# A change to a kernel

A Trainium2 kernel in raw Bass for eight cores. Each change is traced through the code before it is run; then its result is given, and at the end why.

## The inputs

From the reference program:

~~~python
kernel_name = 'mk_seq_postln_d1_jaxref_1024_7baab9'
~~~

The reference program's inputs, by name, type and shape, before any split over the cores:

~~~text
L0_attn_hidden_states: float32 [16, 2048, 1024]
L0_attn_Wq: float32 [1024, 1024]
L0_attn_Wk: float32 [1024, 1024]
L0_attn_Wv: float32 [1024, 2048]
L0_attn_Wg: float32 [1024, 2048]
L0_attn_Wgk1: float32 [1024, 16]
L0_attn_Wgk2: float32 [16, 1024]
L0_attn_bgk2: float32 [1024]
L0_attn_g_norm_w: float32 [512]
L0_attn_Wo: float32 [2048, 1024]
L0_ffn_W_fc: float32 [4096, 1024]
L0_ffn_b_fc: float32 [4096]
L0_ffn_A_fc: float32 [16, 1024]
L0_ffn_B_fc: float32 [4096, 16]
L0_ffn_W_proj: float32 [1024, 4096]
L0_ffn_b_proj: float32 [1024]
L0_ffn_A_proj: float32 [16, 4096]
L0_ffn_B_proj: float32 [1024, 16]
~~~

## The kernel

This version passes the check below. Parts that the changes do not touch are left out, as marked.

~~~python
import contextlib
import math
import numpy as np
import concourse.bass as bass
import concourse.mybir as mybir
from concourse.bass_utils import run_bass_kernel_spmd
F32 = mybir.dt.float32
BF16 = mybir.dt.bfloat16
AF = mybir.ActivationFunctionType
ALU = mybir.AluOpType
AX = mybir.AxisListType
D = 1024
FF = 4096
NT = 8
NTOK = NT * 512
NS = 16 * NT
EPS = 1e-5
MAGIC = 12582912.0
C_NLN16, C_MAGIC, C_NH, C_GNW = 0, 1, 2, 3
# ... lines 20 to 22 left out
C_EL = 28
C_AM = 92
# ... lines 25 to 32 stand in the diff
pe_t1 pe_gk pe_v pe_g pe_kt pe_o pe_kv pe_ot pe_qk pe_lo pe_wo pe_x1t pe_fc pe_pp pe_pj
ve_t1 ve_b ve_scm ve_kt ve_st ve_ogt ve_og ve_q ve_am ve_scl ve_mg ve_ms
ve_wo ve_bn ve_ag ve_xb ve_xt ve_pj ve_b2 ve_a2 ve_y
ac_v ac_g ac_e ac_l ac_eq ac_ss ac_pc ac_mg ac_h ac_xt
# ... lines 37 to 52 left out
T1_AT = {16 * t - 5: t for t in range(1, NT)}
GK_AT = {0: 2, 4: 3}
QK_AT = {2: 1, 6: 2, 10: 3}
for _t in range(1, NT):
    for _h in range(4):
        GK_AT[16 * _t - 4 + _h] = 4 * _t + _h
        QK_AT[16 * _t - 3 + _h] = 4 * _t + _h
P_AMP, P_WO, P_BF, P_BP, P_QF, P_QP, P_END = 32, 64, 80, 84, 85, 117, 149
# ... lines 61 to 73 stand in the diff
def quant_before(g):
    return sum(1 for p in range(P_QF, P_END) if STEP_OF[p] < g)
def qk_before(g):
    return 1 + sum(1 for a in QK_AT if a < g)
def used(p):
    if p < P_WO:
        return "ve_am", p + 1
    if p < P_QF:
        return "ac_pc", p - P_WO + 1
    return "ve_mg", 2 * (p - P_QF + 1)
def stores(p):
    return sum(1 for i in range(p % 2, p + 1, 2) if P_WO <= i < P_BF or i >= P_QF)
def build_program():
    nc = bass.Bass("TRN2", target_bir_lowering=False)
    w = {}
    for name, shape in [
        ("xT", [128, NT * 4096]), ("xin", [NTOK, D]),
        ("Wq", [128, 8192]), ("Wk", [128, 8192]), ("Wv", [128, 16384]), ("Wg", [128, 16384]),
        ("Wgk1", [128, 128]), ("Wgk2", [16, D]), ("bgk2", [1, D]), ("gnw", [128, 4]), ("Wo", [2 * D, D]),
        ("WfcT", [128, 32768]), ("bfc", [128, 32]), ("Afc", [16, D]), ("BfcT", [16, FF]),
        ("WpjT", [128, 32768]), ("bpj", [128, D]), ("Apj", [16, FF]), ("BpjT", [16, D]),
        ("kfc", [128, 3]),
    ]:
        w[name] = nc.dram_tensor(name, shape, F32, kind="ExternalInput").ap()
    kb = nc.dram_tensor("kb", [128, 768], BF16, kind="ExternalInput").ap()
    kone = nc.dram_tensor("kone", [1, 512], BF16, kind="ExternalInput").ap()
    yout = nc.dram_tensor("y", [NTOK, D], F32, kind="ExternalOutput").ap()
    def scratch(name, shape, dt=BF16):
        return nc.dram_tensor(name, shape, dt, kind="Internal").ap()
# ... lines 103 to 108 left out
    wov = w["Wo"].rearrange("(k p) c -> p k c", p=128)
    es = contextlib.ExitStack()
    with es:
        def S_(name, shape, dt=BF16):
            return es.enter_context(nc.sbuf_tensor(name, shape, dt))
# ... lines 114 to 116 left out
        mskT = S_("mskT", [128, 128])
# ... lines 118 to 121 left out
        def col(i, n=1):
            return cols[:, i:i + n]
        def f32(a, n):
            return mem[:, a:a + 2 * n].bitcast(F32)
# ... lines 126 to 132 left out
        xT = [mem[:, 16384 + i * 4096:16384 + (i + 1) * 4096] for i in range(2)]
# ... lines 134 to 137 left out
        gs = [mem[:, 31232 + i * 512:31232 + (i + 1) * 512] for i in range(4)]
        og = [mem[:, 33280 + i * 512:33280 + (i + 1) * 512] for i in range(3)]
# ... lines 140 to 146 stand in the diff
        wo, wfc = wts[:, 0:16384], wts[:, 16384:49152]
        og2 = mem[:, 0:8192]
# ... lines 149 to 152 left out
        bpj = f32(53248, 1024)
        R = [es.enter_context(nc.psum_tensor("r%d" % i, [128, 512], F32)) for i in range(4)]
        O = [es.enter_context(nc.psum_tensor("o%d" % i, [128, 512], F32)) for i in range(2)]
        psc = es.enter_context(nc.psum_tensor("psc", [128, 512], F32))
        pt = es.enter_context(nc.psum_tensor("pt", [128, 1024], BF16))
        PB = [R[2], R[3], O[0], O[1]]
# ... lines 159 to 163 left out
        def x1b(j):
            return og2[:, j * 2048:j * 2048 + 1024]
# ... lines 166 to 200 stand in the diff
                elif P_QF <= p < P_QP:
                    dst = wfc_s[:, (p - P_QF) * 1024:(p - P_QF + 1) * 1024]
                elif p >= P_QP:
                    dst = wpj_s[:, (p - P_QP) * 1024:(p - P_QP + 1) * 1024]
                else:
                    return
                sem, val = used(p)
                e.wait_ge(s[sem], val)
                e.dma_start(out=dst, in_=qb[p % 2]).then_inc(s["qs%d" % (p % 2)], 16)
# ... lines 210 to 216 left out
                            in_=xv[:, 4 * t + j, :]).then_inc(s["x2_%d%d" % (t % 2, j)], 16)
            def load_ring(m):
# ... lines 219 to 230 stand in the diff
                        e.dma_start(out=row[0:1, 0:128], in_=col(C_T1),
                                    allow_slow_non_contiguous=True).then_inc(s["sc_dma"], 16)
                    if g == STEP_OF[p0] + 2:
                        e.wait_ge(s["ve_scl"], 8 * key + 4)
                        e.dma_start(out=col(C_T2), in_=row[0:1, 0:128],
                                    allow_slow_non_contiguous=True).then_inc(s["sc_dma"], 16)
# ... lines 237 to 241 left out
                if g == 116:
                    e.wait_ge(s["pe_qk"], 128)
                    for i in range(2):
                        e.wait_ge(s["qs%d" % i], 16 * stores(P_BF - 2 + i))
                    e.dma_start(out=wo, in_=wo_s[:, :]).then_inc(s["wo_l"], 16)
                if g == 118:
                    e.wait_ge(s["ve_q"], 128)
                    for i in range(4):
                        e.wait_ge(s["so%d" % i], 16 * 4)
                    load_og(0)
            e.wait_ge(s["pe_o"], NS)
# ... lines 253 to 258 stand in the diff
            for i in range(8):
                e.dma_start(out=wfc[:, i * 4096:(i + 1) * 4096],
                            in_=wfc_s[:, i * 4096:(i + 1) * 4096]).then_inc(s["wf%d" % i], 16)
            e.wait_ge(s["pe_lo"], 128)
# ... lines 263 to 286 left out
                for j in range(4):
                    e.wait_ge(s["ys_%d%d" % (i, j)], 16 * (NT // 2))
# ... lines 289 to 295 stand in the diff
                e.dma_start(out=wq[:, h * 2048:(h + 1) * 2048],
                            in_=w["Wq"][:, h * 2048:(h + 1) * 2048]).then_inc(s["wqk%d" % h], 16)
# ... lines 298 to 303 left out
            e.dma_start(out=lor[0:16, 0:1024], in_=w["Afc"][:, :]).then_inc(s["lorl"], 16)
            e.dma_start(out=lor[32:48, 0:4096], in_=w["Apj"][:, :]).then_inc(s["lorl"], 16)
            def state_k(g):
                t, c, h = tch(g)
                e.wait_ge(s["ve_q"], 16 * t + 4 * h + 4)
                if g >= 2:
                    e.wait_ge(s["pe_kt"], g - 1)
                for oo in range(2):
                    o = 2 * h + oo
                    ce = C_EL + (t % 2) * 32 + o * 4 + c
                    kk = e.tensor_scalar(out=ks[g % 2][:, oo * 128:(oo + 1) * 128],
# ... lines 315 to 321 stand in the diff
                    state_k(g + 1)
                if g >= 1:
# ... lines 324 to 327 left out
                    e.tensor_scalar(out=col(C_SSQ + u % 4), in0=col(C_SSQ + u % 4), scalar1=EPS, op0=ALU.add,
                                    scalar2=None).then_inc(s["gp_ms"], 1)
                    e.wait_ge(s["gp_ms"], u + 1)
                    e.tensor_tensor(out=col(C_R + u % 4), in0=col(C_SSQ + u % 4), in1=col(C_NH),
                                    op=ALU.pow).then_inc(s["gp_r"], 1)
                if g % 16 == 1 and g // 16 + 1 < NT:
# ... lines 334 to 337 left out
                    e.dma_start(out=xT[t % 2], in_=w["xT"][:, t * 4096:(t + 1) * 4096]
                                ).then_inc(s["xt%d" % (t % 2)], 16)
            def rstd(n, c0, ag, tmp, done):
                e.wait_ge(s[ag], n)
                e.tensor_scalar(out=lnc[:, c0 + 13:c0 + 14], in0=lnc[:, c0 + 13:c0 + 14], scalar1=EPS, op0=ALU.add,
                                scalar2=None).then_inc(s[tmp], 1)
                e.wait_ge(s[tmp], n)
                e.tensor_tensor(out=lnc[:, c0 + 14:c0 + 15], in0=lnc[:, c0 + 13:c0 + 14], in1=col(C_NH),
                                op=ALU.pow).then_inc(s[done], 1)
            def ln1(t):
# ... lines 348 to 350 left out
                for j in range(4):
# ... lines 352 to 355 left out
                    e.tensor_scalar(out=xj, in0=xj, scalar1=lnc[:, 15 * j + 12:15 * j + 13], op0=ALU.subtract,
                                    scalar2=lnc[:, 15 * j + 14:15 * j + 15], op1=ALU.mult).then_inc(s["gp_xn"], 1)
                    if n == 0:
                        e.wait_ge(s["bpj_l"], 16)
                    e.wait_ge(s["gp_xn"], n + 1)
                    e.tensor_tensor(out=xj, in0=xj, in1=bpj, op=ALU.add).then_inc(s["gp_x1"], 1)
            ln1(0)
            for t in range(NT):
                if t + 1 < NT:
                    ln1(t + 1)
                for j in range(4):
# ... lines 367 to 394 stand in the diff
            gate(1, 0)
# ... lines 396 to 419 stand in the diff
                        e.wait_ge(s["wv%d" % h], 16)
                    for k in range(8):
                        mm = e.matmul(out=R[0][:], lhsT=x0[:, k * 512 + c * 128:k * 512 + (c + 1) * 128],
# ... lines 423 to 432 stand in the diff
                        e.wait_ge(s["wg_%d" % h], 16)
                    for k in range(8):
                        mm = e.matmul(out=R[1][:], lhsT=x0[:, k * 512 + c * 128:k * 512 + (c + 1) * 128],
# ... lines 436 to 456 stand in the diff
                    for d in range(2):
                        b = (2 * h + d) * 512 + c * 128
                        e.matmul(out=psc[:, 0:128], lhsT=ki[:, b:b + 128],
                                 rhs=qg[:, b:b + 128], start=(d == 0), stop=(d == 1))
                    e.wait_ge(s["gp_ks"], g + 1)
                    for d in range(2):
# ... lines 463 to 468 stand in the diff
                    if u >= 2:
                        e.wait_ge(s["ve_og"], u - 1)
                    if prev is not None:
                        e.wait_ge(s["ve_st"], 2 * prev + 2)
# ... lines 473 to 478 left out
                    e.wait_ge(s["ac_v"], u + 1)
                    e.matmul(out=O[u % 2][:], lhsT=scm[u % 4], rhs=vt[u % 3], start=(prev is None),
# ... lines 481 to 498 stand in the diff
                        e.wait_ge(s["ve_ogt"], z)
                    for b in range(4):
                        mm = e.transpose(out=pt[:, b * 128:(b + 1) * 128],
                                         in_=og[z % 3][:, b * 128:(b + 1) * 128], identity=ident[:])
                    mm.then_inc(s["pe_ot"], 1)
                if g in QK_AT:
# ... lines 505 to 546 stand in the diff
                    if i >= 2:
                        e.wait_ge(s["ve_wo"], 8 * t + i - 1)
                    elif t == 0:
                        e.wait_ge(s["ve_mg"], 127 + i)
                        e.wait_ge(s["ac_v" if i == 0 else "ac_g"], NS)
                    else:
                        e.wait_ge(s["ac_h"], 32 * (t - 1) + 31 + i)
                    if t == 0 and i == 0:
                        e.wait_ge(s["wo_l"], 16)
                    if dh == 0:
                        e.wait_ge(s["og2_%d" % j], 16 * (t + 1))
                    for k in range(16):
                        mm = e.matmul(out=R[i % 2][:], lhsT=og2[:, j * 2048 + k * 128:j * 2048 + (k + 1) * 128],
                                      rhs=wo[:, k * 1024 + dh * 512:k * 1024 + (dh + 1) * 512],
                                      start=(k == 0), stop=(k == 15))
                    mm.then_inc(s["pe_wo"], 1)
            def x1_t(t):
                e.wait_ge(s["ve_xb"], 4 * t + 4)
                if t == 0:
                    e.wait_ge(s["ve_ogt"], NS)
                    e.wait_ge(s["ve_kt"], NS)
                for k in range(8):
# ... lines 569 to 571 left out
                    for j in range(4):
                        mm = e.transpose(out=pxt[k % 2][:, j * 128:(j + 1) * 128],
                                         in_=x1b(j)[:, k * 128:(k + 1) * 128], identity=ident[:])
                    mm.then_inc(s["pe_x1t"], 1)
            def proj(t, dh):
                for k in range(32):
                    m = 16 * t + 8 * dh + k // 4
                    if k % 4 == 0:
                        e.wait_ge(s["pr%d" % (m % 4)], 16 * (m // 4 + 1))
                    for j in range(4):
                        if k == 0:
                            if t == 0 and dh == 0:
                                if j < 2:
                                    e.wait_ge(s["ve_st"], 2 * NS - 1 + j)
                                else:
                                    e.wait_ge(s["ve_og"], NS - 3 + j)
                            else:
                                e.wait_ge(s["ve_pj"], 8 * t + 4 * dh - 3 + j)
                        if dh == 0 and j == 0:
                            e.wait_ge(s["ac_h"], 32 * t + k + 1)
                        mm = e.matmul(out=PB[j][:], lhsT=h1[:, k * 512 + j * 128:k * 512 + (j + 1) * 128],
                                      rhs=ring[m % 4][:, (k % 4) * 512:(k % 4 + 1) * 512],
                                      start=(k == 0), stop=(k == 31))
                        if k == 31 and j < 3:
                            mm.then_inc(s["pe_pj"], 1)
                    if k % 4 == 3:
                        mm.then_inc(s["pe_pp"], 1)
            out_proj(0)
            x1_t(0)
            for t in range(NT):
                for o in range(32):
# ... lines 603 to 611 left out
                    for k in range(8):
                        mm = e.matmul(out=R[o % 2][:], lhsT=wfc[:, o * 1024 + k * 128:o * 1024 + (k + 1) * 128],
                                      rhs=x1T[:, k * 512:(k + 1) * 512], start=(k == 0), stop=(k == 7))
                    mm.then_inc(s["pe_fc"], 1)
# ... lines 616 to 618 left out
                if t + 1 < NT:
                    x1_t(t + 1)
# ... lines 621 to 627 stand in the diff
                    if q >= 1:
                        e.wait_ge(s["ve_b"], 2 * q - 1 + oo)
                    e.activation(out=sp[oo], in_=R[2 + oo][:], func=AF.Exp, scale=-1.0).then_inc(s["ac_e"], 1)
                for oo in range(2):
                    e.wait_ge(s["ac_e"], 2 * q + oo + 1)
                    e.activation(out=sp[oo], in_=sp[oo], func=AF.Ln, bias=1.0).then_inc(s["ac_l"], 1)
            def gate_out(q):
                for oo in range(2):
                    o = 2 * (q % 4) + oo
                    ce = C_EL + (q // 4 % 2) * 32 + o * 4
                    i = 2 * (q % 2) + oo
                    e.wait_ge(s["ve_b"], 2 * q + oo + 1)
                    if q >= 2:
                        e.wait_ge(s["ve_q"], 4 * q - 4)
                    if q >= 8:
                        e.wait_ge(s["ve_st"], 2 * (16 * (q // 4 - 1) - 4 + q % 4) + 2)
                    e.activation(out=eq[i], in_=bb[oo], func=AF.Exp, scale=-1.0 / 16.0, bias=col(C_NLN16)
                                 ).then_inc(s["ac_eq"], 1)
# ... lines 646 to 655 stand in the diff
                    e.wait_ge(s["pe_v"], g + 1)
# ... lines 657 to 668 stand in the diff
                        e.wait_ge(s["ac_ss"], u)
                    if u >= 4:
# ... lines 671 to 698 stand in the diff
                    e.wait_ge(s["ve_st"], 2 * NS)
                for k in range(1, 8, 2):
                    e.wait_ge(s["pe_x1t"], 8 * t + k + 1)
                    e.activation(out=x1T[:, k * 512:(k + 1) * 512], in_=pxt[1], func=AF.Copy,
                                 bias=0.0).then_inc(s["ac_xt"], 1)
# ... lines 704 to 706 left out
            for i in range(2):
                e.wait_ge(s["qs%d" % i], 16 * stores(P_END - 2 + i))
            for t in range(NT):
                for o in range(32):
                    e.wait_ge(s["pe_fc"], 32 * t + o + 1)
                    e.activation(out=h1[:, o * 512:(o + 1) * 512], in_=R[o % 2][:], func=AF.Gelu,
                                 scale=col(C_SF), bias=col(C_BFC + o)).then_inc(s["ac_h"], 1)
                if t + 1 < NT:
# ... lines 715 to 721 stand in the diff
                    e.wait_ge(s["pe_gk"], 8 * t)
                e.tensor_copy(out=t1a[0:16, :], in_=R[2][0:16, :]).then_inc(s["ve_t1"], 1)
            def scan(q):
                for oo in range(2):
                    e.wait_ge(s["ac_l"], 2 * q + oo + 1)
                    if q >= 1:
# ... lines 728 to 736 stand in the diff
                        last = 4 * (q % 4) + 3 if q < 8 else 16 * (q // 4) - 4 + q % 4
                        e.wait_ge(s["pe_o"], last + 1)
# ... lines 739 to 745 stand in the diff
                crcp, cs, cr2 = (C_RCPF, C_SF, C_R2F) if key == 0 else (C_RCPP, C_SP, C_R2P)
                if step == 0:
                    e.wait_ge(s["ve_am"], 32 * (key + 1))
                    e.tensor_reduce(out=col(C_T1), in_=col(C_AM + 32 * key, 32), op=ALU.max,
                                    axis=AX.X).then_inc(s["ve_scl"], 1)
                elif step == 2:
                    e.wait_ge(s["sc_dma"], 32 * key + 16)
                    e.tensor_reduce(out=cols[0:1, C_T0:C_T0 + 1], in_=row[0:1, 0:128], op=ALU.max,
                                    axis=AX.X).then_inc(s["ve_scl"], 1)
                    e.wait_ge(s["ve_scl"], v0 + 2)
                    e.memset(row[0:1, 0:128], 1.0).then_inc(s["ve_scl"], 1)
                    e.wait_ge(s["ve_scl"], v0 + 3)
                    e.tensor_scalar(out=row[0:1, 0:128], in0=row[0:1, 0:128], scalar1=cols[0:1, C_T0:C_T0 + 1],
                                    op0=ALU.mult, scalar2=None).then_inc(s["ve_scl"], 1)
                elif step == 4:
                    e.wait_ge(s["sc_dma"], 32 * key + 32)
                    e.tensor_scalar(out=col(cs), in0=col(C_T2), scalar1=1.0 / 127.0, op0=ALU.mult,
                                    scalar2=None).then_inc(s["ve_scl"], 1)
                    e.reciprocal(out=col(C_T0), in_=col(C_T2)).then_inc(s["ve_scl"], 1)
                    e.wait_ge(s["ve_scl"], v0 + 6)
                    e.tensor_scalar(out=col(crcp), in0=col(C_T0), scalar1=127.0, op0=ALU.mult,
                                    scalar2=None).then_inc(s["ve_scl"], 1)
# ... lines 768 to 777 stand in the diff
                    t1_out(T1_AT[g])
                if g < NS:
# ... lines 780 to 782 left out
                        e.wait_ge(s["pe_o"], g - 3)
                    e.tensor_mul(scm[g % 4], psc[:, 0:128], mskT[:]).then_inc(s["ve_scm"], 1)
# ... lines 785 to 791 stand in the diff
                    prev = before(u)
                    for d in range(2):
# ... lines 794 to 796 left out
                        if prev is None:
                            e.tensor_copy(out=sl, in_=R[2 + d][:]).then_inc(s["ve_st"], 1)
                        else:
# ... lines 800 to 805 stand in the diff
                        e.wait_ge(s["so%d" % (z % 4)], 16 * (z // 4))
                    e.tensor_copy(out=ogT[z % 4], in_=pt[:, 0:512]).then_inc(s["ve_ogt"], 1)
                if 0 <= u < NS:
                    e.wait_ge(s["gp_r"], u + 1)
                    if u >= 3:
                        e.wait_ge(s["pe_ot"], u - 2)
# ... lines 812 to 836 stand in the diff
            def norm(n, src, c0, bn, ag):
                for hf in range(2):
                    e.bn_stats(out=lnc[:, c0 + 6 * hf:c0 + 6 * hf + 6],
                               in_=src[:, hf * 512:(hf + 1) * 512]).then_inc(s[bn], 1)
                e.wait_ge(s[bn], 2 * n + 2)
                e.bn_aggr(out=lnc[:, c0 + 12:c0 + 14], in_=lnc[:, c0:c0 + 12]).then_inc(s[ag], 1)
            def ln1(t):
                def to_bf(j):
                    n = 4 * t + j
                    e.wait_ge(s["gp_rs"], n + 1)
                    e.tensor_scalar(out=x1b(j), in0=xr[t % 2][:, j * 1024:(j + 1) * 1024],
                                    scalar1=lnc[:, 15 * j + 12:15 * j + 13], op0=ALU.subtract,
                                    scalar2=lnc[:, 15 * j + 14:15 * j + 15], op1=ALU.mult).then_inc(s["ve_xb"], 1)
                for j in range(4):
                    n = 4 * t + j
                    xj = xr[t % 2][:, j * 1024:(j + 1) * 1024]
                    sem, val = xs(t, j)
                    e.wait_ge(s[sem], val)
                    for dh in range(2):
                        e.wait_ge(s["pe_wo"], 8 * t + 2 * j + dh + 1)
                        e.tensor_tensor(out=xj[:, dh * 512:(dh + 1) * 512], in0=R[dh][:],
                                        in1=xj[:, dh * 512:(dh + 1) * 512], op=ALU.add).then_inc(s["ve_wo"], 1)
# ... lines 859 to 869 left out
            def add_proj(t, dh):
                for j in range(4):
                    xj = xr[t % 2][:, j * 1024 + dh * 512:j * 1024 + (dh + 1) * 512]
                    if j < 3:
                        e.wait_ge(s["pe_pj"], 6 * t + 3 * dh + j + 1)
                    else:
                        e.wait_ge(s["pe_pp"], 16 * t + 8 * dh + 8)
                    e.wait_ge(s["gp_x1"], 4 * t + j + 1)
                    e.scalar_tensor_tensor(out=xj, in0=PB[j][:], scalar=col(C_SP), op0=ALU.mult, in1=xj,
                                           op1=ALU.add).then_inc(s["ve_pj"], 1)
            def ln2(t):
                def finish(j):
# ... lines 882 to 884 left out
                    e.tensor_scalar(out=xj, in0=xj, scalar1=lnc[:, 60 + 15 * j + 12:60 + 15 * j + 13],
                                    op0=ALU.subtract, scalar2=lnc[:, 60 + 15 * j + 14:60 + 15 * j + 15],
# ... lines 887 to 907 left out
def host_constants():
    import ml_dtypes
    bf = ml_dtypes.bfloat16
    kb = np.zeros((128, 768), dtype=bf)
    kb[:, 0:128] = np.eye(128, dtype=np.float32).astype(bf)
    jj, ii = np.meshgrid(np.arange(128), np.arange(128), indexing="ij")
    kb[:, 128:256] = np.where(jj <= ii, np.float32(1.0), 0.0).astype(bf)
    kb[:, 256:768] = np.where(np.arange(512) % 128 == 0, np.float32(0.0), 1.0).astype(bf)[None, :]
    kone = np.ones((1, 512), dtype=bf)
    kfc = np.zeros((128, 3), dtype=np.float32)
    kfc[:, 0] = -math.log(16.0)
    kfc[:, 1] = MAGIC
    kfc[:, 2] = -0.5
    return kb, kone, kfc
def blocks(a, n):
    return np.ascontiguousarray(a.reshape(8, 128, a.shape[1] // n, n).transpose(1, 2, 0, 3)).reshape(128, -1)
def kernel(**inputs):
    kb, kone, kfc = host_constants()
# ... lines 926 to 928 left out
    common = {
# ... lines 930 to 935 left out
        "WfcT": blocks(np.ascontiguousarray(v["L0_ffn_W_fc"].T), 128),
        "bfc": np.ascontiguousarray(v["L0_ffn_b_fc"].reshape(32, 128).T),
        "Afc": np.ascontiguousarray(v["L0_ffn_A_fc"]), "BfcT": np.ascontiguousarray(v["L0_ffn_B_fc"].T),
        "WpjT": np.ascontiguousarray(
            v["L0_ffn_W_proj"].T.reshape(32, 128, 2, 512).transpose(1, 2, 0, 3)).reshape(128, -1),
        "bpj": np.ascontiguousarray(np.broadcast_to(v["L0_ffn_b_proj"].reshape(1, D), (128, D))),
        "Apj": np.ascontiguousarray(v["L0_ffn_A_proj"]), "BpjT": np.ascontiguousarray(v["L0_ffn_B_proj"].T),
        "kb": kb, "kone": kone, "kfc": kfc,
    }
    in_maps = []
    for core in range(8):
# ... lines 947 to 949 left out
        m["xT"] = np.ascontiguousarray(xc.reshape(NT, 512, 8, 128).transpose(3, 0, 2, 1)).reshape(128, -1)
        in_maps.append(m)
    res = run_bass_kernel_spmd(nc, in_maps, core_ids=list(range(8)))
    out = np.concatenate([res.results[c]["y"].reshape(2, 2048, D) for c in range(8)], axis=0)
    return out.astype(np.float32)
~~~

## The check

Each version is built for the chip and then run in the instruction-level simulator with its race detector on. The run must end, and the outputs must be finite and agree with the reference within bounds. A version can fail by a data race, a semaphore race, a deadlock, NaN or inf, wrong values, a read of memory that it has not written, or a refusal by the build. The simulator fills memory that was never written with NaN and refuses most reads of bytes that still belong to an earlier tile. The race detector takes semaphore waits and drains, with what follows from them, as order. Queue order serves between TensorE's matmuls and transposes, except in the row-tile case below; on another engine it does not order a compute instruction's write after an earlier compute instruction's read, whatever the distance. It also counts as data races, when nothing orders them, two engines on one PSUM bank and 32-partition quadrant, reads included; two matmuls from different row tiles of one tiling mode into one bank and quadrant; and two Pool instructions in which different Q7 cores both read or both write the same 16 partitions, the cores being counted from each operand's start partition. A wait on an engine's compute instruction covers its earlier compute instructions. Most reads of SBUF or PSUM bytes last written under another tensor's name are refused, padding included.

## Change 1, to the kernel above

~~~diff
--- before.py
+++ after.py
@@ -25,8 +25,8 @@
 C_BFC = 156
 N_COLS = 188
 SEMS = """
-const wg1 wg2 lorl xt0 xt1 wqk0 wqk1 wqk2 wqk3 wv0 wv1 wv2 wv3 wg_0 wg_1 wg_2 wg_3
-ql0 ql1 qs0 qs1 so0 so1 so2 so3 sc_dma wo_l bpj_l
+const one wg1 wg2 lorl xta0 xta1 xt0 xt1 wqk0 wqk1 wqk2 wqk3 wv0 wv1 wv2 wv3 wg_0 wg_1 wg_2 wg_3
+ql0 ql1 ql2 qs0 qs1 so0 so1 so2 so3 sc_dma wo_l bpj_l
 wf0 wf1 wf2 wf3 wf4 wf5 wf6 wf7 og2_0 og2_1 og2_2 og2_3
 x2_00 x2_01 x2_02 x2_03 x2_10 x2_11 x2_12 x2_13 ys_00 ys_01 ys_02 ys_03 ys_10 ys_11 ys_12 ys_13
 pr0 pr1 pr2 pr3
@@ -61,13 +61,13 @@
 def piece_steps():
     out = {g: [] for g in range(NS + 2)}
     p = 0
-    for g in range(15, NS):
-        n = 1 + (1 if g >= 16 and g % 16 >= 12 else 0) + (1 if 16 <= g < 48 and g % 16 >= 12 else 0)
-        for _ in range(n):
-            if p < P_END:
+    for g in range(10, NS):
+        top = P_QF if g < NS // 2 else P_END
+        for _ in range(3 if g < NS // 2 and g % 16 >= 12 else 1):
+            if p < top:
                 out[g].append(p)
                 p += 1
-    assert p == P_END
+    assert p == P_END and out[NS // 2] == [P_QF]
     return out
 PIECES = piece_steps()
 STEP_OF = {p: g for g in PIECES for p in PIECES[g]}
@@ -140,7 +140,7 @@
         ogT = [mem[:, 34816 + i * 512:34816 + (i + 1) * 512] for i in range(4)]
         scm = [mem[:, 36864 + i * 128:36864 + (i + 1) * 128] for i in range(4)]
         junk = mem[:, 37376:37888]
-        wst = [f32(37888 + i * 2048, 1024) for i in range(2)]
+        wst = [f32(37888, 1024), f32(39936, 1024), f32(53248, 1024)]
         qb = [mem[:, 41984 + i * 1024:41984 + (i + 1) * 1024] for i in range(2)]
         lor = mem[:, 44032:49152]
         wgk2, t1a, msk0 = mem[:, 49152:50176], mem[:, 50176:50688], mem[:, 50688:51200]
@@ -166,35 +166,34 @@
         block = es.enter_context(nc.Block())
         @block.sync
         def _(e):
+            e.dma_start(out=t1a[16:17, :], in_=kone[:, :]).then_inc(s["one"], 16)
+            e.dma_start(out=col(C_NLN16, 3), in_=w["kfc"][:, :]).then_inc(s["const"], 16)
+            e.dma_start(out=msk0, in_=kb[:, 256:768]).then_inc(s["const"], 16)
+            e.dma_start(out=mskT[:], in_=kb[:, 128:256]).then_inc(s["const"], 16)
             e.dma_start(out=ident[:], in_=kb[:, 0:128]).then_inc(s["const"], 16)
-            e.dma_start(out=mskT[:], in_=kb[:, 128:256]).then_inc(s["const"], 16)
-            e.dma_start(out=msk0, in_=kb[:, 256:768]).then_inc(s["const"], 16)
-            e.dma_start(out=col(C_NLN16, 3), in_=w["kfc"][:, :]).then_inc(s["const"], 16)
             e.dma_start(out=col(C_GNW, 4), in_=w["gnw"][:, :]).then_inc(s["const"], 16)
             e.dma_start(out=col(C_BFC, 32), in_=w["bfc"][:, :]).then_inc(s["const"], 16)
-            e.dma_start(out=t1a[16:17, :], in_=kone[:, :]).then_inc(s["const"], 16)
-            e.dma_start(out=bpj, in_=w["bpj"][:, :]).then_inc(s["bpj_l"], 16)
             def load_piece(p):
                 if p >= P_END:
                     return
-                if p >= 2:
-                    sem, val = used(p - 2)
+                if p >= 3:
+                    sem, val = used(p - 3)
                     e.wait_ge(s[sem], val)
                 if p < P_AMP:
-                    dst, src = wst[p % 2], w["WfcT"][:, p * 1024:(p + 1) * 1024]
+                    dst, src = wst[p % 3], w["WfcT"][:, p * 1024:(p + 1) * 1024]
                 elif p < P_WO:
-                    dst, src = wst[p % 2], w["WpjT"][:, (p - P_AMP) * 1024:(p - P_AMP + 1) * 1024]
+                    dst, src = wst[p % 3], w["WpjT"][:, (p - P_AMP) * 1024:(p - P_AMP + 1) * 1024]
                 elif p < P_BF:
-                    dst, src = wst[p % 2], wov[:, p - P_WO, :]
+                    dst, src = wst[p % 3], wov[:, p - P_WO, :]
                 elif p < P_BP:
-                    dst, src = wst[p % 2][0:16, :], w["BfcT"][:, (p - P_BF) * 1024:(p - P_BF + 1) * 1024]
+                    dst, src = wst[p % 3][0:16, :], w["BfcT"][:, (p - P_BF) * 1024:(p - P_BF + 1) * 1024]
                 elif p < P_QF:
-                    dst, src = wst[p % 2][32:48, :], w["BpjT"][:, :]
+                    dst, src = wst[p % 3][32:48, :], w["BpjT"][:, :]
                 elif p < P_QP:
-                    dst, src = wst[p % 2], w["WfcT"][:, (p - P_QF) * 1024:(p - P_QF + 1) * 1024]
+                    dst, src = wst[p % 3], w["WfcT"][:, (p - P_QF) * 1024:(p - P_QF + 1) * 1024]
                 else:
-                    dst, src = wst[p % 2], w["WpjT"][:, (p - P_QP) * 1024:(p - P_QP + 1) * 1024]
-                e.dma_start(out=dst, in_=src).then_inc(s["ql%d" % (p % 2)], 16)
+                    dst, src = wst[p % 3], w["WpjT"][:, (p - P_QP) * 1024:(p - P_QP + 1) * 1024]
+                e.dma_start(out=dst, in_=src).then_inc(s["ql%d" % (p % 3)], 16)
             def store_piece(p):
                 if P_WO <= p < P_BF:
                     dst = wo_s[:, (p - P_WO) * 1024:(p - P_WO + 1) * 1024]
@@ -219,12 +218,12 @@
                 e.dma_start(out=ring[m % 4],
                             in_=wpj_s[:, (m % 16) * 2048:(m % 16 + 1) * 2048]).then_inc(s["pr%d" % (m % 4)], 16)
             for g in range(NS + 2):
-                if g == 12:
-                    load_piece(0)
-                    load_piece(1)
+                if g == 8:
+                    for p in range(3):
+                        load_piece(p)
                 for p in PIECES[g]:
                     store_piece(p)
-                    load_piece(p + 2)
+                    load_piece(p + 3)
                 for key, p0 in ((0, P_AMP - 1), (1, P_WO - 1)):
                     if g == STEP_OF[p0] + 1:
                         e.wait_ge(s["ve_scl"], 8 * key + 1)
@@ -253,6 +252,9 @@
             e.wait_ge(s["gp_ks"], NS)
             for j in range(4):
                 load_x(0, j)
+            sem, val = used(P_END - 1)
+            e.wait_ge(s[sem], val)
+            e.dma_start(out=bpj, in_=w["bpj"][:, :]).then_inc(s["bpj_l"], 16)
             e.wait_ge(s["pe_g"], NS)
             for i in range(2):
                 e.wait_ge(s["qs%d" % i], 16 * stores(P_END - 2 + i))
@@ -289,7 +291,9 @@
         @block.gpsimd
         def _(e):
             e.dma_start(out=wgk1[:], in_=w["Wgk1"][:, :]).then_inc(s["wg1"], 16)
-            e.dma_start(out=xT[0], in_=w["xT"][:, 0:4096]).then_inc(s["xt0"], 16)
+            for i in range(2):
+                e.dma_start(out=xT[0][:, i * 2048:(i + 1) * 2048],
+                            in_=w["xT"][:, i * 2048:(i + 1) * 2048]).then_inc(s["xta%d" % i], 16)
             e.dma_start(out=wgk2[0:16, :], in_=w["Wgk2"][:, :]).then_inc(s["wg2"], 16)
             e.dma_start(out=wgk2[16:17, :], in_=w["bgk2"][:, :]).then_inc(s["wg2"], 16)
             for h in range(4):
@@ -315,7 +319,7 @@
                                          in0=ki[:, o * 512 + c * 128:o * 512 + (c + 1) * 128],
                                          scalar1=col(ce), op0=ALU.mult, scalar2=None)
                 kk.then_inc(s["gp_ks"], 1)
-            e.wait_ge(s["const"], 112)
+            e.wait_ge(s["const"], 96)
             state_k(0)
             for g in range(NS + 1):
                 if g + 1 < NS:
@@ -367,28 +371,50 @@
                     rstd(4 * t + j + 1, 60 + 15 * j, "ve_a2", "gp_v2", "gp_r2")
         @block.tensor
         def _(e):
-            e.wait_ge(s["const"], 112)
             def low_rank(t):
-                e.wait_ge(s["xt%d" % (t % 2)], 16 * (t // 2 + 1))
+                if t > 0:
+                    e.wait_ge(s["xt%d" % (t % 2)], 16 * ((t + 1) // 2))
                 for k in range(8):
+                    if t == 0 and k % 4 == 0:
+                        e.wait_ge(s["xta%d" % (k // 4)], 16)
                     mm = e.matmul(out=R[2][0:16, :], lhsT=wgk1[:, k * 16:(k + 1) * 16],
                                   rhs=xT[t % 2][:, k * 512:(k + 1) * 512], start=(k == 0), stop=(k == 7))
                 mm.then_inc(s["pe_t1"], 1)
             def gate(q, oo):
                 o = 2 * (q % 4) + oo
+                e.wait_ge(s["ve_t1"], q // 4 + 1)
                 e.matmul(out=R[2 + oo][:], lhsT=wgk2[0:17, o * 128:(o + 1) * 128], rhs=t1a[0:17, :],
                          start=True, stop=True).then_inc(s["pe_gk"], 1)
             def q_or_k(q, i):
                 t, o = q // 4, 2 * (q % 4) + i % 2
                 wt = wq if i < 2 else wk
+                if i >= 2:
+                    e.wait_ge(s["ve_q"], 4 * q + i - 1)
                 for k in range(8):
-                    mm = e.matmul(out=R[i][:], lhsT=wt[:, o * 1024 + k * 128:o * 1024 + (k + 1) * 128],
+                    mm = e.matmul(out=R[i % 2][:], lhsT=wt[:, o * 1024 + k * 128:o * 1024 + (k + 1) * 128],
                                   rhs=xT[t % 2][:, k * 512:(k + 1) * 512], start=(k == 0), stop=(k == 7))
                 mm.then_inc(s["pe_qk"], 1)
+            def lora(p, hf):
+                n = p - P_QF
+                if n == 0:
+                    e.wait_ge(s["lorl"], 32)
+                    e.wait_ge(s["ac_pc"], P_QF - P_WO)
+                if p < P_QP:
+                    for k in range(4 * hf, 4 * hf + 4):
+                        mm = e.matmul(out=R[hf][:, (k % 4) * 128:(k % 4 + 1) * 128],
+                                      lhsT=lor[0:16, k * 128:(k + 1) * 128],
+                                      rhs=lor[0:16, 1024 + n * 128:1024 + (n + 1) * 128],
+                                      start=True, stop=True)
+                else:
+                    dh, k = (p - P_QP) // 16, 2 * ((p - P_QP) % 16) + hf
+                    mm = e.matmul(out=R[hf][:], lhsT=lor[32:48, k * 128:(k + 1) * 128],
+                                  rhs=lor[32:48, 4096 + dh * 512:4096 + (dh + 1) * 512],
+                                  start=True, stop=True)
+                mm.then_inc(s["pe_lo"], 1)
             e.wait_ge(s["wg1"], 16)
             low_rank(0)
             e.wait_ge(s["wg2"], 32)
-            e.wait_ge(s["ve_t1"], 1)
+            e.wait_ge(s["one"], 16)
             gate(0, 0)
             gate(0, 1)
             e.wait_ge(s["ac_e"], 1)
@@ -396,24 +422,22 @@
             e.wait_ge(s["ac_e"], 2)
             gate(1, 1)
             e.wait_ge(s["wqk0"], 32)
-            q_or_k(0, 0)
-            q_or_k(0, 1)
-            e.wait_ge(s["ac_e"], 3)
-            q_or_k(0, 2)
-            e.wait_ge(s["ac_e"], 4)
-            q_or_k(0, 3)
+            for i in range(4):
+                q_or_k(0, i)
+            e.wait_ge(s["const"], 96)
             for g in range(NS + 2):
                 u, z = g - 1, g - 2
                 nq, nl = qk_before(g), quant_before(g)
                 qk_last = g == 0 or g - 1 in QK_AT
                 lo_last = g > 0 and nl > quant_before(g - 1)
+                lo_now = g >= NS // 2 and g < NS
                 if g < NS:
                     t, c, h = tch(g)
                     x0 = xT[t % 2]
-                    if lo_last:
+                    if qk_last:
+                        e.wait_ge(s["ve_q"], 4 * nq - 1)
+                    elif lo_last:
                         e.wait_ge(s["ve_mg"], 2 * nl - 1)
-                    elif qk_last:
-                        e.wait_ge(s["ve_q"], 4 * nq - 3)
                     else:
                         e.wait_ge(s["ac_v"], g)
                     if t == 0 and c == 0:
@@ -423,10 +447,20 @@
                                       rhs=wv[:, h * 4096 + k * 512:h * 4096 + (k + 1) * 512],
                                       start=(k == 0), stop=(k == 7))
                     mm.then_inc(s["pe_v"], 1)
-                    if lo_last:
+                    if g in T1_AT:
+                        e.wait_ge(s["ve_st"], 2 * z + 1)
+                        low_rank(T1_AT[g])
+                    if g in GK_AT and g not in QK_AT:
+                        for oo in range(2):
+                            if g > 0:
+                                e.wait_ge(s["ve_st"], 2 * z + 1 + oo)
+                            else:
+                                e.wait_ge(s["ac_e"], 3 + oo)
+                            gate(GK_AT[g], oo)
+                    if qk_last:
+                        e.wait_ge(s["ve_q"], 4 * nq)
+                    elif lo_last:
                         e.wait_ge(s["ve_mg"], 2 * nl)
-                    elif qk_last:
-                        e.wait_ge(s["ve_q"], 4 * nq - 2)
                     else:
                         e.wait_ge(s["ac_g"], g)
                     if t == 0 and c == 0:
@@ -436,21 +470,6 @@
                                       rhs=wg[:, h * 4096 + k * 512:h * 4096 + (k + 1) * 512],
                                       start=(k == 0), stop=(k == 7))
                     mm.then_inc(s["pe_g"], 1)
-                if g in T1_AT:
-                    if qk_last:
-                        e.wait_ge(s["ve_q"], 4 * nq - 1)
-                    else:
-                        e.wait_ge(s["ve_st"], 2 * z + 1)
-                    low_rank(T1_AT[g])
-                if g in GK_AT:
-                    for oo in range(2):
-                        if qk_last:
-                            e.wait_ge(s["ve_q"], 4 * nq - 1 + oo)
-                        else:
-                            e.wait_ge(s["ve_st"], 2 * z + 1 + oo)
-                        e.wait_ge(s["ve_t1"], GK_AT[g] // 4 + 1)
-                        gate(GK_AT[g], oo)
-                if g < NS:
                     e.wait_ge(s["ve_q"], 16 * t + 4 * h + 4)
                     if g >= 1:
                         e.wait_ge(s["ve_kt"], g)
@@ -463,6 +482,9 @@
                         mm = e.transpose(out=pkt[:, d * 128:(d + 1) * 128],
                                          in_=ks[g % 2][:, d * 128:(d + 1) * 128], identity=ident[:])
                     mm.then_inc(s["pe_kt"], 1)
+                    if lo_now:
+                        e.wait_ge(s["ac_v"], g + 1)
+                        lora(PIECES[g][0], 0)
                 if 0 <= u < NS:
                     tu, cu, hu = tch(u)
                     prev = before(u)
@@ -481,18 +503,19 @@
                              stop=True).then_inc(s["pe_o"], 1)
                     e.wait_ge(s["ve_kt"], u + 1)
                     for d in range(2):
-                        if g in GK_AT:
+                        if g in GK_AT and g not in QK_AT:
                             e.wait_ge(s["ac_e"], 2 * GK_AT[g] + d + 1)
                         elif g in T1_AT and d == 0:
                             e.wait_ge(s["ve_t1"], T1_AT[g] + 1)
-                        elif qk_last:
-                            e.wait_ge(s["ve_q"], 4 * nq - 1 + d)
-                        elif u == 0:
-                            e.wait_ge(s["ac_e"], 2 * GK_AT[0] + d + 1)
+                        elif u in GK_AT and (u in QK_AT or u == 0):
+                            e.wait_ge(s["ac_e"], 2 * GK_AT[u] + d + 1)
                         else:
                             e.wait_ge(s["ve_st"], 2 * u - 1 + d)
                         e.matmul(out=R[2 + d][:], lhsT=kt[u % 2][:, d * 128:(d + 1) * 128], rhs=vt[u % 3],
                                  start=True, stop=True).then_inc(s["pe_kv"], 1)
+                if lo_now:
+                    e.wait_ge(s["ac_g"], g + 1)
+                    lora(PIECES[g][0], 1)
                 if z >= 0:
                     e.wait_ge(s["ve_og"], z + 1)
                     if z >= 1:
@@ -505,42 +528,16 @@
                     q = QK_AT[g]
                     if q < 4:
                         e.wait_ge(s["wqk%d" % q], 32)
-                    e.wait_ge(s["ac_v"], g + 1)
-                    q_or_k(q, 0)
-                    e.wait_ge(s["ac_g"], g + 1)
-                    q_or_k(q, 1)
-                    e.wait_ge(s["ve_st"], 2 * u + 1)
-                    q_or_k(q, 2)
-                    e.wait_ge(s["ve_st"], 2 * u + 2)
-                    q_or_k(q, 3)
-                first = True
-                for p in PIECES[g]:
-                    if p < P_QF:
-                        continue
-                    n = p - P_QF
-                    if p == P_QF:
-                        e.wait_ge(s["lorl"], 32)
-                        e.wait_ge(s["ac_pc"], P_QF - P_WO)
-                    for hf in range(2):
-                        if not first:
-                            e.wait_ge(s["ve_mg"], 2 * n - 1 + hf)
-                        elif g in QK_AT:
-                            e.wait_ge(s["ve_q"], 4 * qk_before(g + 1) - 3 + hf)
-                        else:
-                            e.wait_ge(s["ac_v" if hf == 0 else "ac_g"], g + 1)
-                        if p < P_QP:
-                            for k in range(4 * hf, 4 * hf + 4):
-                                mm = e.matmul(out=R[hf][:, (k % 4) * 128:(k % 4 + 1) * 128],
-                                              lhsT=lor[0:16, k * 128:(k + 1) * 128],
-                                              rhs=lor[0:16, 1024 + n * 128:1024 + (n + 1) * 128],
-                                              start=True, stop=True)
-                        else:
-                            dh, k = (p - P_QP) // 16, 2 * ((p - P_QP) % 16) + hf
-                            mm = e.matmul(out=R[hf][:], lhsT=lor[32:48, k * 128:(k + 1) * 128],
-                                          rhs=lor[32:48, 4096 + dh * 512:4096 + (dh + 1) * 512],
-                                          start=True, stop=True)
-                        mm.then_inc(s["pe_lo"], 1)
-                    first = False
+                    for i in range(4):
+                        if i < 2 and lo_now:
+                            e.wait_ge(s["ve_mg"], 2 * (PIECES[g][0] - P_QF) + 1 + i)
+                        elif i < 2:
+                            e.wait_ge(s["ac_v" if i == 0 else "ac_g"], g + 1)
+                        if i == 2 and g in GK_AT:
+                            for oo in range(2):
+                                e.wait_ge(s["ve_st"], 2 * u + 1 + oo)
+                                gate(GK_AT[g], oo)
+                        q_or_k(q, i)
             def out_proj(t):
                 for i in range(8):
                     j, dh = i // 2, i % 2
@@ -621,7 +618,6 @@
                 proj(t, 1)
         @block.scalar
         def _(e):
-            e.wait_ge(s["const"], 112)
             def gate_in(q):
                 for oo in range(2):
                     e.wait_ge(s["pe_gk"], 2 * q + oo + 1)
@@ -646,10 +642,12 @@
                     e.activation(out=ek[i], in_=bb[oo], func=AF.Exp, scale=1.0 / 16.0).then_inc(s["ac_eq"], 1)
                     e.activation(out=col(ce, 4), in_=bb[oo].rearrange("p (c n) -> p c n", n=128)[:, :, 127],
                                  func=AF.Exp, scale=-1.0 / 16.0).then_inc(s["ac_eq"], 1)
+            e.wait_ge(s["const"], 32)
             gate_in(0)
             gate_out(0)
             gate_in(1)
             gate_out(1)
+            e.wait_ge(s["const"], 96)
             for g in range(NS + 1):
                 u = g - 1
                 if g < NS:
@@ -657,12 +655,15 @@
                     if g >= 3:
                         e.wait_ge(s["pe_kv"], 2 * (g - 3) + 2)
                     e.activation(out=vt[g % 3], in_=R[0][:], func=AF.Copy, bias=0.0).then_inc(s["ac_v"], 1)
+                if g in GK_AT and g not in QK_AT:
+                    gate_in(GK_AT[g])
+                if g < NS:
                     e.wait_ge(s["pe_g"], g + 1)
                     if g >= 4:
                         e.wait_ge(s["ve_og"], g - 3)
                     e.activation(out=gs[g % 4], in_=R[1][:], func=AF.Silu).then_inc(s["ac_g"], 1)
-                if g in GK_AT:
-                    gate_in(GK_AT[g])
+                if u in GK_AT:
+                    gate_out(GK_AT[u])
                 if u >= 0:
                     e.wait_ge(s["pe_o"], u + 1)
                     if u >= 1:
@@ -671,28 +672,27 @@
                         e.wait_ge(s["gp_r"], u - 3)
                     e.activation(out=junk, in_=O[u % 2][:], func=AF.Square, scale=1.0 / math.sqrt(512.0),
                                  accum_out=col(C_SSQ + u % 4)).then_inc(s["ac_ss"], 1)
-                if g in GK_AT:
-                    gate_out(GK_AT[g])
-                for p in PIECES[g]:
-                    if p < P_WO:
-                        continue
-                    e.wait_ge(s["ql%d" % (p % 2)], 16 * (p // 2 + 1))
+                if g in GK_AT and g in QK_AT:
+                    gate_in(GK_AT[g])
+                for p in [p for p in PIECES[g] if P_WO <= p < P_QF] + [p for p in PIECES[g + 1] if p >= P_QF]:
+                    e.wait_ge(s["ql%d" % (p % 3)], 16 * (p // 3 + 1))
                     if p < P_BF:
                         if stores(p) > 1:
                             e.wait_ge(s["qs%d" % (p % 2)], 16 * (stores(p) - 1))
-                        e.activation(out=qb[p % 2], in_=wst[p % 2], func=AF.Copy,
+                        e.activation(out=qb[p % 2], in_=wst[p % 3], func=AF.Copy,
                                      scale=col(C_GNW + (p - P_WO) % 4)).then_inc(s["ac_pc"], 1)
                     elif p < P_BP:
                         e.wait_ge(s["ve_scl"], 8)
                         b = 1024 + (p - P_BF) * 1024
-                        e.activation(out=lor[0:16, b:b + 1024], in_=wst[p % 2][0:16, :], func=AF.Copy,
+                        e.activation(out=lor[0:16, b:b + 1024], in_=wst[p % 3][0:16, :], func=AF.Copy,
                                      scale=cols[0:16, C_R2F:C_R2F + 1]).then_inc(s["ac_pc"], 1)
                     elif p < P_QF:
                         e.wait_ge(s["ve_scl"], 16)
-                        e.activation(out=lor[32:48, 4096:5120], in_=wst[p % 2][32:48, :], func=AF.Copy,
+                        e.activation(out=lor[32:48, 4096:5120], in_=wst[p % 3][32:48, :], func=AF.Copy,
                                      scale=cols[32:48, C_R2P:C_R2P + 1]).then_inc(s["ac_pc"], 1)
                     else:
-                        e.activation(out=wst[p % 2], in_=wst[p % 2], func=AF.Identity, bias=col(C_MAGIC),
+                        e.wait_ge(s["ve_scl"], 16)
+                        e.activation(out=wst[p % 3], in_=wst[p % 3], func=AF.Identity, bias=col(C_MAGIC),
                                      scale=col(C_RCPF if p < P_QP else C_RCPP)).then_inc(s["ac_mg"], 1)
             def x1_t(t):
                 if t == 0:
@@ -715,7 +715,6 @@
                     x1_t(t + 1)
         @block.vector
         def _(e):
-            e.wait_ge(s["const"], 112)
             def t1_out(t):
                 e.wait_ge(s["pe_t1"], t + 1)
                 if t >= 1:
@@ -728,9 +727,11 @@
                         e.wait_ge(s["ac_eq"], 6 * (q - 1) + 3 * oo + 3)
                     e.tensor_tensor_scan(out=bb[oo], data0=msk0, data1=sp[oo], initial=0.0, op0=ALU.mult,
                                          op1=ALU.add).then_inc(s["ve_b"], 1)
-            def q_k_out(q):
+            def q_k_out(q, also):
                 for i in range(4):
                     o, oo = 2 * (q % 4) + i % 2, i % 2
+                    if i == 2 and also is not None:
+                        scan(also)
                     e.wait_ge(s["pe_qk"], 4 * q + i + 1)
                     e.wait_ge(s["ac_eq"], 6 * q + 3 * oo + 2)
                     if i == 0 and q >= 4:
@@ -739,7 +740,7 @@
                         e.wait_ge(s["gp_ks"], last + 1)
                     dst = qg if i < 2 else ki
                     ex = eq if i < 2 else ek
-                    e.tensor_tensor(out=dst[:, o * 512:(o + 1) * 512], in0=R[i][:], in1=ex[2 * (q % 2) + oo],
+                    e.tensor_tensor(out=dst[:, o * 512:(o + 1) * 512], in0=R[i % 2][:], in1=ex[2 * (q % 2) + oo],
                                     op=ALU.mult).then_inc(s["ve_q"], 1)
             def scales(key, n, step):
                 v0 = 8 * key
@@ -768,10 +769,20 @@
                     e.tensor_scalar(out=col(cr2), in0=col(C_T0), scalar1=254.0, op0=ALU.mult,
                                     scalar2=None).then_inc(s["ve_scl"], 1)
                     e.wait_ge(s["ve_scl"], v0 + 8)
+            def merge(p, hf):
+                n = p - P_QF
+                e.wait_ge(s["ac_mg"], n + 1)
+                if hf == 0 and stores(p) > 1:
+                    e.wait_ge(s["qs%d" % (p % 2)], 16 * (stores(p) - 1))
+                e.wait_ge(s["pe_lo"], 2 * n + hf + 1)
+                e.scalar_tensor_tensor(out=qb[p % 2][:, hf * 512:(hf + 1) * 512],
+                                       in0=wst[p % 3][:, hf * 512:(hf + 1) * 512], scalar=MAGIC,
+                                       op0=ALU.subtract, in1=R[hf][:], op1=ALU.add).then_inc(s["ve_mg"], 1)
             t1_out(0)
+            e.wait_ge(s["const"], 96)
             scan(0)
             scan(1)
-            q_k_out(0)
+            q_k_out(0, None)
             for g in range(NS + 2):
                 u, z = g - 1, g - 2
                 if g in T1_AT:
@@ -785,7 +796,9 @@
                     if g >= 2:
                         e.wait_ge(s["pe_kv"], 2 * g - 2)
                     e.tensor_copy(out=kt[g % 2], in_=pkt).then_inc(s["ve_kt"], 1)
-                if g in GK_AT:
+                if g >= NS // 2 and g < NS:
+                    merge(PIECES[g][0], 0)
+                if g in GK_AT and g not in QK_AT:
                     scan(GK_AT[g])
                 if 0 <= u < NS:
                     tu, cu, hu = tch(u)
@@ -800,6 +813,8 @@
                             e.scalar_tensor_tensor(out=sl, in0=sl, scalar=col(C_EL + (tu % 2) * 32 + o * 4 + cu),
                                                    op0=ALU.mult, in1=R[2 + d][:],
                                                    op1=ALU.add).then_inc(s["ve_st"], 1)
+                if g >= NS // 2 and g < NS:
+                    merge(PIECES[g][0], 1)
                 if z >= 0:
                     e.wait_ge(s["pe_ot"], z + 1)
                     if z >= 4:
@@ -812,25 +827,12 @@
                     e.scalar_tensor_tensor(out=og[u % 3], in0=O[u % 2][:], scalar=col(C_R + u % 4), op0=ALU.mult,
                                            in1=gs[u % 4], op1=ALU.mult).then_inc(s["ve_og"], 1)
                 if g in QK_AT:
-                    q_k_out(QK_AT[g])
+                    q_k_out(QK_AT[g], GK_AT[g] if g in GK_AT else None)
                 for p in PIECES[g]:
                     if p < P_WO:
-                        e.wait_ge(s["ql%d" % (p % 2)], 16 * (p // 2 + 1))
-                        e.tensor_reduce(out=col(C_AM + p), in_=wst[p % 2], op=ALU.max, axis=AX.X,
+                        e.wait_ge(s["ql%d" % (p % 3)], 16 * (p // 3 + 1))
+                        e.tensor_reduce(out=col(C_AM + p), in_=wst[p % 3], op=ALU.max, axis=AX.X,
                                         apply_absolute_value=True).then_inc(s["ve_am"], 1)
-                    elif p >= P_QF:
-                        n = p - P_QF
-                        if n == 0:
-                            e.wait_ge(s["ve_scl"], 16)
-                        e.wait_ge(s["ac_mg"], n + 1)
-                        if stores(p) > 1:
-                            e.wait_ge(s["qs%d" % (p % 2)], 16 * (stores(p) - 1))
-                        for hf in range(2):
-                            e.wait_ge(s["pe_lo"], 2 * n + hf + 1)
-                            e.scalar_tensor_tensor(out=qb[p % 2][:, hf * 512:(hf + 1) * 512],
-                                                   in0=wst[p % 2][:, hf * 512:(hf + 1) * 512], scalar=MAGIC,
-                                                   op0=ALU.subtract, in1=R[hf][:],
-                                                   op1=ALU.add).then_inc(s["ve_mg"], 1)
                 for key, p0 in ((0, P_AMP - 1), (1, P_WO - 1)):
                     if STEP_OF[p0] <= g <= STEP_OF[p0] + 2:
                         scales(key, 32, 2 * (g - STEP_OF[p0]))
~~~

### Trace

**Step 1. Hunks in order.**
- Semaphores: adds `one`, `xta0`, `xta1`, `ql2`.
- `piece_steps`: pieces from g=10, up to 3 a step, with one quantising piece a step from g=64.
- `wst`: third buffer at `mem` 53248, the place of `bpj`.
- sync prologue: `const` DMAs reordered, the ones row moved to `one`, the `bpj` load removed; slots and sems become p % 3.
- sync loop: first loads at g=8, three of them.
- sync tail: `bpj` load after `used(P_END - 1)`.
- gpsimd: xT[0] in halves on `xta0`/`xta1`; `const` wait becomes 96.
- tensor: opening `const` wait moved; `low_rank`, `gate`, `q_or_k` (R[0], R[1] only), new `lora`; gates, LoRA and kv waits reordered.
- scalar: `const` wait split into 32 and 96; `gate_in`/`gate_out` moved; quantising pass one step early.
- vector: `const` wait moved; `scan` inside `q_k_out`; `merge` split out.

**Step 2. Piece schedule.** Do the asserts hold? NS=128, P_QF=85. Steps 10 and 11 give 2, steps 12 to 15 give 12, total 14. Steps 16–31 give 12+12, total 38; 32–47 total 62. Steps 48–59 give 74, 60–62 give 83, and 63 gives the last 2 under the cap of 85. Steps 64 to 127 place 85 to 148. p ends at 149 and `out[64] == [85]`. The asserts hold. `PIECES[g + 1]` at g=128 is key 129, which `range(NS + 2)` creates.

**Step 3. Third staging buffer.** Can `bpj` and `wst[2]` collide? Both are views of `mem`. The tail waits `used(148)`, that is `ve_mg` >= 2*(148-85+1) = 128, the last merge. Merges wait `ac_mg`, which waits `ql`, so every load, ACT rewrite and read of the slot precedes the `bpj` DMA. The gpsimd consumer still has `e.wait_ge(s["bpj_l"], 16)`. In the earlier code those bytes held `bpj` from the start. Closed.

**Step 4. Slot reuse and `ql`.** Load p waits `used(p - 3)`, and the consumer of p-3 waited `ql%3` at 16*((p-3)//3+1). So each `ql` has one increment in flight. Quantising piece 85 is rewritten by ACT at g=63, and its load is issued after piece 82, at step 62. Piece 86 follows 83. No cycle arises here.

**Step 5. The constants.** The sync queue now issues, with nothing between them:
`col(C_NLN16, 3)` on `const`, `msk0` on `const`, `mskT`, `ident`, then `gnw` and `bfc`, each `.then_inc(s["const"], 16)`. Six DMAs make 96. The four waits of 96 (gpsimd, tensor, scalar's second, vector) are totals and cover everything.

Scalar's first wait is different: `e.wait_ge(s["const"], 32)`, placed before `gate_in(0)` and `gate_out(0)`. `gate_out` reads `bias=col(C_NLN16)`, written by the first DMA. Does 32 mean that the first two have landed? All six may be in flight when ACT reaches that wait; by the printed lines sync waits on nothing until `load_piece(3)` at g=10, which comes after all of them are issued. The Trainium skill's DMA page says completion is not FIFO per issuing engine, that two DMAs in flight sharing a semaphore can let a wait pass before the earlier one has landed, and that an intermediate value does not tell which bytes have. So 32 can be made of `mskT` and `ident`, or of 16 partial counts from several DMAs. On HWDGE the sequencer even posts 16 - k at once for a DMA on k engines.

Does another wait close it? `gate_out(0)` also waits `ve_b` >= 1. Vector's `scan(0)` runs only after vector's `e.wait_ge(s["const"], 96)`. So the read of `C_NLN16` is in fact ordered after all six landed, through `ve_b`. `gate_in` uses `scale=-1.0` and `bias=1.0`, with no read of `cols` by the printed lines. Hence the data themselves are safe, but the wait at 32 is still one that different increments can meet. That is the semaphore race as the check defines it, independent of whether the bytes behind it are guarded elsewhere.

**Step 6. Is the 32 perhaps met only when all are done?** No line makes ACT reach it late; it is the first scalar instruction printed after the function definitions. Nothing on sync separates the second DMA from the third. The finding stands.

**Step 7. `xt` sums.** t=1: `xt1` 16; t=2: `xt0` 16*(3//2) = 16, the first increment of `xt0` now; t=3: 32; t=4: 32. These agree with two parities. The halves have own semaphores `xta0` and `xta1`, awaited at k=0 and k=4. The gate waits `one` at 16. All closed.

**Step 8. Banks R[0], R[1].** `q_or_k(q, 2)` waits `ve_q` 4q+1 and i=3 waits 4q+2, which free R[0] and R[1]. V at the next step waits `ve_q` 4nq-1 and G waits 4nq. At g=2, q=1: next V at g=3 has nq=2, waits 7 and 8, matching. `lora(…, 0)` waits `ac_v` g+1 and `lora(…, 1)` waits `ac_g` g+1; V at g=65 waits `ve_mg` 1 and G 2. When both occur (g=77), q/k i=0 waits `ve_mg` 2*13+1 = 27 and i=1 waits 28. Ordered.

**Step 9. Banks R[2], R[3].** g=12: gate(4) after `ve_st` 21, 22; kv(11) after `ac_e` 9, 10. g=13: kv(12) takes `ve_st` 23, 24, then gate(5) waits `ve_st` 25, 26. g=14: kv(13) has u=13 in both tables and waits `ac_e` 11, 12. g=1: kv(0) waits `ac_e` 5, 6 from gate(2). Reads precede rewrites.

**Step 10. Cycles at g=13.** Vector's `q_k_out(4, 5)` needs `ac_eq` from `gate_out(4)`, which ACT runs at step 13 before the Square. Then `scan(5)` needs `ac_l` from `gate_in(5)`, which needs the two gates that PE issues after i=0 and 1; i=2 waits only `ve_q` 17, already given. At g=64 `merge(85, 0)` needs `pe_lo` 1, issued after `pe_kt`, whose bank vector empties just before. No cycle is found.

**Step 11. Weighing.** Bank, slot and cycle checks close in the printed lines. The remaining fault is scalar's partial wait of 32 on `const`, a semaphore with six unordered DMA increments outstanding. It is met at ACT's first wait, before anything else could fail. The forecast is a semaphore race. The residual doubt is whether the detector grants order to DMAs issued on one queue.

Verdict before the run: it fails with a semaphore race (chance of passing: 18 in 100).

### Result

The version failed with a semaphore race.

~~~text
SemaphoreRace: Activation (I-16471) waits for semaphore $100 const >= 32, which can be met by SP (I-47) (incremented it to 16), SP (I-48) (incremented it to 32) and also by SP (I-51) (incremented it to 80), SP (I-52) (incremented it to 96): on hardware the wait may pass after either.
~~~

## Trying a fix

Step 5 found it: Activation's `const >= 32` can be met by SP I-51 and I-52 as well as I-47 and I-48. Dropping that wait suffices, because `gate_in` reads no loaded constant and `gate_out(0)` waits `ve_b`, behind Vector's total of 96.

~~~diff
--- before.py
+++ after.py
@@ -643,5 +643,4 @@
                     e.activation(out=col(ce, 4), in_=bb[oo].rearrange("p (c n) -> p c n", n=128)[:, :, 127],
                                  func=AF.Exp, scale=-1.0 / 16.0).then_inc(s["ac_eq"], 1)
-            e.wait_ge(s["const"], 32)
             gate_in(0)
             gate_out(0)
~~~

Every remaining `const` wait asks for all 96, so no subset of the six DMAs can meet one. The read of `C_NLN16` is ordered through Vector's wait and `ve_b`; `gate_in(0)` touches only `R`, `sp` and immediates. The count and the issue order stay. The recounted bank, slot and cycle checks hold, but the early message may hide a later fault in the reordered loops or in lines left out. Chance of passing: 80 in 100.

The patched version passed the check.

The run confirms that no partial wait on `const` is left and that `ve_b`, with Vector's full total behind it, orders the read of `C_NLN16`; the patched version was not run on a chip. The patch removes the reported race by deleting a wait that the data did not need. The order on which the data rest is the same with and without it, so for a chip the patch only quiets the check. It adds no order and gives up no part of the change's issue order or overlap. The printed lines show no other place to mend.

## Why change 1 failed

A count below the total of the increments in flight on a semaphore names no particular DMA. The check's message applies that rule, and the Trainium skill's DMA page agrees: completion is not FIFO per issuing engine. Before the change every wait on `const` asked for 112, the total of seven DMAs. By the printed code a chip would not have read stale bytes (not run), so here only the checker objects.

The trace in hindsight. Step 5 decided it, together with the `ve_b` path that it found to protect the data and on which the patched version relies. Step 6 confirmed that nothing separates the second DMA from the third.

Step 8 is false in "V at g=65 waits `ve_mg` 1 and G 2". `QK_AT` holds 61 to 64 for t=4, so 64 is a key and `qk_last` holds at g=65. `nq` is 20, and the waits are `ve_q` 79 and 80. `ve_mg` 1 and 2 are waited at g=64 by `q_or_k` i=0 and i=1, so the banks stay ordered.

Step 5's "sync waits on nothing until `load_piece(3)` at g=10" rested on left-out loop lines; the finding does not need it. Step 5's "16 partial counts" is short: all six loads span 128 partitions, so in each DMA every engine adds one, and a count of 32 takes 32 of them; the finding stands. The result settles the doubt in step 11: queue order gave these DMAs no order.

To carry over. When a change lets an engine start after only some of several DMAs that share a semaphore, check that every increment which the awaited count leaves out is ordered after the wait, or after the increments that the wait counts. Issue order on one queue gives neither.
